# A change to a kernel

A Trainium2 kernel in raw Bass. Each change is traced through the code before it is run; then its result is given, and at the end why.

## The inputs

From the reference program:

~~~python
kernel_name = 'mk_xattn_ffn_d1_seqx_r4_57e658'
~~~

The reference program's inputs, by name, type and shape:

~~~text
x: float32 [4, 512, 256]
ctx_1024: float32 [4, 1601, 256]
L0_xattn_Wq: float32 [256, 256]
L0_xattn_bq: float32 [256]
L0_xattn_Wk: float32 [256, 256]
L0_xattn_bk: float32 [256]
L0_xattn_Wv: float32 [256, 256]
L0_xattn_bv: float32 [256]
L0_xattn_Wo: float32 [256, 256]
L0_xattn_bo: float32 [256]
L0_ffn_gate_w: float32 [8, 256]
L0_ffn_w_up: float32 [8, 768, 256]
L0_ffn_w_down: float32 [8, 256, 384]
L0_ffn_sg_gate: float32 [384, 256]
L0_ffn_sg_up: float32 [384, 256]
L0_ffn_sg_down: float32 [256, 384]
~~~

## The kernel

This version passes the check below. Parts that the changes do not touch are left out, as marked.

~~~python
from contextlib import ExitStack
import concourse.bass as bass
from concourse import mybir
P = 128
F32 = mybir.dt.float32
F32R = mybir.dt.float32r
BF16 = mybir.dt.bfloat16
I32 = mybir.dt.int32
ALU = mybir.AluOpType
ACT = mybir.ActivationFunctionType
AX = mybir.AxisListType
NUM_HEADS = 16
# ... lines 13 to 15 left out
DMA = 16
def build(nc, x, ctxT, wqT, bq, wkT, bk, wvT, bv, woT, bo, gwT, wupT, wdnT, sgT, suT, sdT, out):
    B, S, D = x.shape
    H = NUM_HEADS
    DK = D // H
    HG = P // 32
    NG = H // HG
    HH = P // DK
    C = D // P
    QT = S // P
    N = B * S
    T = N // P
    E = gwT.shape[1]
    HALF = sgT.shape[1]
    M = HALF // P
# ... lines 31 to 39 stand in the diff
    ROWS = DK * len(Q_PART)
    assert S == 512 and D == 256 and H == 2 * HH and ROWS == 96
    with ExitStack() as ctx:
        def sb(name, shape, dt=F32):
# ... lines 44 to 52 stand in the diff
        xs_all = sb("x_res", [P, T, D])
        wdn = sb("w_down", [P, M, E * D])
        wsg = sb("w_sg", [P, C, HALF])
        wsu = sb("w_su", [P, C, HALF])
        wsd = sb("w_sd", [P, M, D])
        gw = sb("gate_w", [P, C, E])
        ident = sb("ident", [P, P])
        identb = sb("identb", [P, P], BF16)
# ... lines 61 to 73 stand in the diff
        mean = sb("mean", [P, T])
        rstd = sb("rstd", [P, T])
        std = sb("std", [P, T])
        credit = sb("credit", [P, 2])
        KB = 256
        REGION = 140 * KB
        with nc.sbuf_tensor("attention", [P, REGION], F32) as attention:
            pass
        MOE = 39 * KB
# ... lines 83 to 89 stand in the diff
        with nc.sbuf_tensor("wup", [P, C, E * 2 * HALF], F32) as wup:
            pass
        wup_lo = sb("wup_lo", [P, C, E * 2 * HALF], F32R)
        region, size, used = [attention], [REGION], [0]
        def part(words):
            lo = used[0]
            used[0] += words
            assert used[0] <= size[0], used[0] / KB
            return region[0][:, lo:lo + words]
# ... lines 99 to 119 left out
        wq = part(C * D).rearrange("p (c n) -> p c n", c=C)
        wk = part(C * D).rearrange("p (c n) -> p c n", c=C)
        wv = part(C * D).rearrange("p (c n) -> p c n", c=C)
        wo = part(C * D).rearrange("p (c n) -> p c n", c=C)
        bv_bc = part(D)
        bo_bc = part(D)
# ... lines 126 to 135 stand in the diff
        TE = T * E
        parts_of(moe, C * N)
        e_x = part(2 * D).rearrange("p (a d) -> p a d", a=2)
        e_sg = part(2 * HALF).rearrange("p (a d) -> p a d", a=2)
# ... lines 140 to 148 stand in the diff
        lg, io, io8, oh1, oh2, ra, rb, rslot = (te() for _ in range(8))
        selb = part(TE // 2).bitcast(BF16).rearrange("p (t e) -> p t e", e=E)
        m1, m2, i1, i2, dl, ex, sm = (part(T) for _ in range(7))
        k128 = part(E * T).rearrange("p (e k) -> p e k", e=E)
        upto = part(E * E).rearrange("p (a b) -> p a b", a=E)
        tot, tiles_of, ends, base = (part(E) for _ in range(4))
        ee = part(E * E).rearrange("p (a b) -> p a b", a=E)
# ... lines 156 to 167 stand in the diff
            ("val_ready", "part1_ready", "rem_ready", "part2_ready", "parts_ready"))
        rows_in = [sem("rows_in0"), sem("rows_in1")]
        mpart_step, mparts_ready, max_in = (sem(n) for n in
            ("mpart_step", "mparts_ready", "max_in"))
        bo_added = sem("bo_added")
        pv_full, pv_free = sem("pv_full"), sem("pv_free")
        a_full, a_free, b_full, b_free = sem("a_full"), sem("a_free"), sem("b_full"), sem("b_free")
# ... lines 175 to 192 stand in the diff
            return 1 if k < 2 else min(HG, 512 // (S - k * P))
        R_JOBS = [(k, h, heads_in_pair(k)) for k in range(QT - 1, -1, -1) for h in range(0, HG, heads_in_pair(k))]
        A_GRP = len(R_JOBS)
# ... lines 196 to 207 left out
        assert [n for kind, n in SLOT if kind == "R"] == list(range(A_GRP))
        assert [n for kind, n in SLOT if kind == "S"] == list(range(S_N))
# ... lines 210 to 217 left out
        assert B == 4
        assert A_PER % 2 == 0 and B_PER % 3 == 0 and B_SLOT % 3 == 0
        def bank(par):
            return Bk[:, (par - B) % 3, :]
# ... lines 222 to 228 stand in the diff
        block = ctx.enter_context(nc.Block())
        @block.sync
        def _(sp):
            x_t = x.rearrange("b (k p) d -> b p k d", p=P)
            def load_x(b):
                sp.dma_start(xs_all[:, b * QT:(b + 1) * QT, :], x_t[b]).then_inc(ld_x[b], DMA)
            def load_ctx(b, done):
                sp.dma_start(cT[:, :, b * S:(b + 1) * S],
                             ctxT[b].rearrange("(c p) n -> p c n", p=P)[:, :, 0:S]).then_inc(done, DMA)
# ... lines 238 to 252 left out
            def stack(half, u):
                for a, (dst, order) in enumerate(((qstack, Q_PART), (kstack, K_PART))):
                    sp.wait_ge(parts_ready, 2 * u + a + 1)
                    for j, part_of in enumerate(order):
                        sp.dma_start(dst[DK * j:DK * (j + 1), half, :, :],
                                     parts[:, a, part_of, :]).then_inc(rows_in[half], DMA)
            def max_rows(g, n):
                sp.wait_ge(b_free, n + 1)
                h = g % 2 * HG
# ... lines 262 to 271 stand in the diff
                if not final:
                    sp.wait_ge(a_full, A_PRO + b * A_PER - 1)
                    sp.dma_start(cV, ctxT[bass.ds(b + 1, 1)].rearrange("o (c p) n -> p (o c) n", p=P)[:, :, 0:S]
# ... lines 275 to 281 stand in the diff
                if final:
# ... lines 283 to 339 stand in the diff
            g.memset(ident[:], 0.0).then_inc(pads, 1)
            pool.wait_ge(pads, 1)
            g.affine_select(out=ident[:], in_=ident[:], compare_op=ALU.not_equal, fill=1.0, base=0,
                            pattern=[[-1, P]], channel_multiplier=1).then_inc(consts, 1)
# ... lines 344 to 348 left out
            g.affine_select(out=identb[:], in_=identb[:], compare_op=ALU.not_equal, fill=1.0, base=0,
                            pattern=[[-1, P]], channel_multiplier=1).then_inc(consts, 1)
            g.affine_select(out=maskb[:], in_=maskb[:], compare_op=ALU.is_ge, fill=MASKED, base=0,
                            pattern=[[-1, P]], channel_multiplier=1).then_inc(consts, 1)
            g.affine_select(out=beforeb[:], in_=beforeb[:], compare_op=ALU.is_ge, fill=1.0, base=0,
                            pattern=[[-1, P]], channel_multiplier=1).then_inc(consts, 1)
            pool.wait_ge(consts, 4)
            g.memset(kstack[ROWS:P], 1.0).then_inc(fills, 1)
# ... lines 357 to 365 stand in the diff
            pool.wait_ge(xs_ready, B)
            g.tensor_tensor(xs_all[:], xs_all[:],
                            bo_bc.rearrange("p (o d) -> p o d", o=1).to_broadcast([P, T, D]),
                            ALU.add).then_inc(bo_added, 1)
            def pool_turn(signal, count):
                pool.wait_ge(signal, count)
                pool.sem_inc(pool_turns)
            def remainders(u):
                for a in range(2):
                    pool_turn(part1_ready, 2 * u + a + 1)
                    g.tensor_tensor(rem[:, a, :], val[:, a, :], parts[:, a, 0, :], ALU.subtract).then_inc(rem_ready, 1)
            def part3(u):
                for a in range(2):
                    pool_turn(part2_ready, 2 * u + a + 1)
                    g.tensor_tensor(parts[:, a, 2, :], rem[:, a, :], parts[:, a, 1, :],
                                    ALU.subtract).then_inc(parts_ready, 1)
            def mask_group(n, last=False, split=None):
                if split is not None:
                    remainders(split)
                for k in range(QT):
# ... lines 386 to 390 left out
                    g.affine_select(out=diag, in_=diag, compare_op=ALU.is_ge, fill=0.0, base=0,
                                    pattern=[[0, HG], [1, P]], channel_multiplier=-1).then_inc(p_masked, 1)
# ... lines 393 to 399 left out
            g.iota(io, [[0, T], [1, E]], base=0, channel_multiplier=0,
                   allow_small_or_imprecise_dtypes=True).then_inc(rconsts, 1)
            g.iota(io8, [[0, T], [1, E]], base=E, channel_multiplier=0,
                   allow_small_or_imprecise_dtypes=True).then_inc(rconsts, 1)
            g.iota(k128, [[0, E], [P, T]], base=0, channel_multiplier=0,
                   allow_small_or_imprecise_dtypes=True).then_inc(rconsts, 1)
            g.iota(tio, [[1, NT], [0, E]], base=0, channel_multiplier=0,
                   allow_small_or_imprecise_dtypes=True).then_inc(rconsts, 1)
            g.memset(upto, 1.0).then_inc(rconsts, 1)
# ... lines 409 to 434 stand in the diff
            def ln_transposes(b):
                pe.wait_ge(xs_ready, b + 1)
                for c in range(C):
                    for j in range(QT):
                        last = tr(Bk[:, 2 * LN_PAIR[b] + c, j * P:(j + 1) * P],
                                  xs[b % 2][:, j, c * P:(c + 1) * P], ident[:])
                last.then_inc(b_full, 1)
            def rowmax_scores(g, j, n, par):
# ... lines 443 to 446 left out
                for i in range(heads):
                    h = g % 2 * HG + h0 + i
                    dst = pair(A, par)[:, i // in_bank, i % in_bank * w:(i % in_bank + 1) * w]
# ... lines 450 to 470 left out
            def probs_v(g, count, k):
                if k == 0:
                    pe.wait_ge(pv_free, count)
                pe.wait_ge(p_masked, count * QT + k + 1)
# ... lines 475 to 508 left out
            pe.wait_ge(fills, 3)
# ... lines 510 to 520 left out
            def slot(g, count, n_b, par_b, rows=None, projection=None, wait_rows=None,
# ... lines 522 to 528 left out
                for kind, j in SLOT:
# ... lines 530 to 533 left out
                    elif kind == "S":
                        if j == 0:
                            pe.wait_ge(max_in, DMA * (count + 1))
# ... lines 537 to 543 left out
            def ln2_transposes(b):
                pe.wait_ge(xs_ready, B + b + 1)
# ... lines 546 to 551 left out
            def logits(b):
                if b == 0:
                    pe.wait_ge(ld_moe, DMA * (4 + M))
# ... lines 555 to 567 left out
            def batch(b, final):
                n_a, par_a = A_PRO + b * A_PER, A_PRO
                n_b, par_b = B_ATT + b * B_PER, B_ATT
                count = b * NG
# ... lines 572 to 577 left out
                for g in range(1, NG):
# ... lines 579 to 581 left out
                    rows = None if final and g == 3 else (n_a, par_a)
                    slot(g, count + g, n_b, par_b, rows, projection, wait_rows)
# ... lines 584 to 597 left out
                pe.wait_ge(pv_free, count + NG)
# ... lines 599 to 626 left out
                for k in range(QT):
                    for c in range(C):
                        last = mm(pair(A, par_a)[:, k // 2, (k % 2) * D:(k % 2 + 1) * D],
                                  attnT[:, c, k * P:(k + 1) * P], wo[:, c, :], start=c == 0, stop=c == C - 1)
                last.then_inc(a_full, 1)
                if not final:
                    pe.wait_ge(a_free, n_a)
# ... lines 634 to 643 stand in the diff
                    last.then_inc(s_up, 1)
            def shared_down(b):
                pe.wait_ge(s_yfree, b + 1)
                for m in range(M):
                    pe.wait_ge(s_h, b * M + m + 1)
                    for j in range(QT):
                        last = mm(Bk[:, 2 + j // 2, (j % 2) * D:(j % 2 + 1) * D], sg[:, m, j * P:(j + 1) * P],
                                  wsd[:, m, :], start=m == 0 and j % 2 == 0, stop=m == M - 1,
                                  skip_group_check=True)
                last.then_inc(s_y, 1)
# ... lines 654 to 664 left out
            rank = Bk[:, 2, 0:TE].rearrange("p (t e) -> p t e", e=E)
            mm(rank, beforeb[:], selb, start=True, stop=False, skip_group_check=True)
            for s in range(1, T):
                mm(rank[:, s:T, :], onesb[:], selb[:, 0:T - s, :], start=False, stop=s == T - 1,
                   skip_group_check=True)
            for t in range(T):
# ... lines 671 to 679 stand in the diff
                for c in range(C):
                    last = tr(Bk[:, 0, c * P:(c + 1) * P], e_x[:, a, c * P:(c + 1) * P], ident[:])
                last.then_inc(e_xt, 1)
            def expert(t):
                return pe.value_load(expert_of[0:1, bass.ds(t, 1)], min_val=0, max_val=E - 1)
            def up(t, a, e):
                pe.wait_ge(e_xTr, t + 1)
                for i in range(2):
                    for c in range(C):
                        cols = bass.ds(e * (2 * HALF) + i * HALF, HALF)
                        dst = A[:, 2 * a + i, 0:HALF]
# ... lines 691 to 699 left out
            def down(t, a, e, load=None):
                pe.wait_ge(e_hTr, t + 1)
                pe.wait_ge(e_yr, t + 1)
                for m in range(M):
                    last = mm(Bk[:, 2, 0:D], e_hT[:, a, m, :], wdn[:, m, bass.ds(e * D, D)],
                              start=m == 0, stop=m == M - 1)
                    if m == 1 and load is not None:
                        e_next = expert(load)
# ... lines 708 to 713 stand in the diff
            pe.wait_ge(e_in[1], DMA)
            pe.wait_ge(e_xTr, 1)
            rows_t(1)
# ... lines 717 to 723 stand in the diff
            with pe.Fori(0, (NT - 3) // 2) as i:
                t = 2 * i + 1
                for a in (1, 0):
                    pe.wait_ge(e_hTr, t)
                    hidden_t(t, a)
                    e_down = expert(t - 1)
                    pe.wait_ge(e_in[a], DMA * (i + (2 if a else 3)))
# ... lines 731 to 734 left out
            e_last = [expert(t) for t in range(NT - 3, NT)]
            pe.wait_ge(e_hTr, NT - 2)
            hidden_t(NT - 2, 1)
            down(NT - 3, 0, e_last[0])
            pe.wait_ge(e_hTr, NT - 1)
# ... lines 740 to 750 stand in the diff
            def deviations(i, lo, hi):
                act.wait_ge(ln_step, 5 * (i + 1))
# ... lines 753 to 764 left out
            def ln_copy(b):
                act.wait_ge(b_full, LN_JOB[b] + 1)
                copy(xnT[:, :, b * S:(b + 1) * S], pair(Bk, LN_PAIR[b])).then_inc(b_free, 1)
# ... lines 768 to 790 left out
            def ln2_copies(b):
                for c in range(C):
                    n = B_LN2[b] + c
                    act.wait_ge(b_full, n + 1)
                    copy(xn2T[:, c, b * S:(b + 1) * S], bank(n)).then_inc(b_free, 1)
            def p_v(g, count):
                act.wait_ge(pv_full, count + 1)
                copy(oT[:, g, :], pv_bank).then_inc(pv_free, 1)
            def batch(b, final):
                n, par = B_ATT + b * B_PER, B_ATT
                n_a = A_PRO + b * A_PER
                count = b * NG
# ... lines 803 to 833 left out
            ln2_copies(2)
            logits_copy(0)
# ... lines 836 to 855 stand in the diff
                act.wait_ge(e_xt, t + 1)
                copy(e_xT_hi[:, a], Bk[:, 0, 0:C * P].rearrange("p (c n) -> p c n", c=C)).then_inc(e_xhi, 1)
            def silu(t, a):
                act.wait_ge(e_up, t + 1)
                nc.scalar.activation(e_sg[:, a, :], A[:, 2 * a, 0:HALF], ACT.Silu).then_inc(e_sgr, 1)
            def hidden_t(t, a):
                act.wait_ge(e_ht, t + 1)
                copy(e_hT[:, a], Bk[:, 1, 0:M * P].rearrange("p (c n) -> p c n", c=M)).then_inc(e_hTr, 1)
# ... lines 864 to 870 left out
            with act.Fori(0, (NT - 3) // 2) as i:
# ... lines 872 to 875 left out
                hidden_t(t + 1, 0)
                rows_t(t + 3, 0)
# ... lines 878 to 885 stand in the diff
            def moments(i, lo, hi, seen):
                me, mo, qe, qo = (stats[:, lo:hi, k] for k in (1, 4, 2, 5))
                mean_, a, c = mean[:, lo:hi], st_a[:, lo:hi], st_c[:, lo:hi]
                dve.wait_ge(st_done, seen)
                v.tensor_tensor(mean_, me, mo, ALU.add).then_inc(ln_step, 1)
                v.tensor_tensor(c, qe, qo, ALU.add).then_inc(ln_step, 1)
                v.tensor_tensor(a, me, mo, ALU.subtract).then_inc(ln_step, 1)
                dve.wait_ge(ln_step, 5 * i + 3)
                v.scalar_tensor_tensor(out=a, in0=a, scalar=0.25, in1=a, op0=ALU.mult,
                                       op1=ALU.mult).then_inc(ln_step, 1)
                v.tensor_scalar(mean_, mean_, 0.5, None, ALU.mult).then_inc(mean_done, 1)
                v.tensor_scalar(c, c, 1.0 / D, EPS, ALU.mult, ALU.add).then_inc(mean_done, 1)
                dve.wait_ge(ln_step, 5 * i + 4)
                dve.wait_ge(mean_done, 3 * i + 2)
                v.tensor_tensor(a, a, c, ALU.add).then_inc(ln_step, 1)
# ... lines 901 to 909 left out
            def statistics(b):
                dve.wait_ge(ld_x[b], DMA)
                for j in range(QT):
                    v.bn_stats(stats[:, b * QT + j, :], xs_all[:, b * QT + j, :]).then_inc(st_done, 1)
# ... lines 914 to 919 left out
            def remainders(u):
                for a in range(2):
                    dve.wait_ge(part1_ready, 2 * u + a + 1)
                    v.tensor_tensor(rem[:, a, :], val[:, a, :], parts[:, a, 0, :], ALU.subtract).then_inc(rem_ready, 1)
# ... lines 924 to 930 left out
            normalised(0, lambda j: xs[0][:, j:j + 1, :]).then_inc(xs_ready, 1)
# ... lines 932 to 936 left out
            def add_v(n, par):
# ... lines 938 to 940 left out
                v.tensor_tensor(vaug[:, :, :, 0:DK], vv, bb, ALU.add).then_inc(a_free, 1)
            dve.wait_ge(fills, 3)
# ... lines 943 to 947 left out
            normalised(1, lambda j: xs[1][:, j:j + 1, :]).then_inc(xs_ready, 1)
            def rowmax(j, n, par):
                k, h, heads = R_JOBS[j]
                dve.wait_ge(a_full, n + 1)
                if k:
                    src = pair(A, par)[:, :, 0:heads // 2 * (k + 1) * P].rearrange("p a (h n) -> p a h n",
                                                                                 h=heads // 2)
                    dst = mneg[:, k, h:h + heads].rearrange("p (a h) -> p a h", a=2)
                else:
                    src = pair(A, par)[:, 0, :].rearrange("p (h n) -> p h n", h=HG)
                    dst = mneg[:, k, :]
                v.tensor_reduce(dst, src, AX.X, ALU.max, negate=True).then_inc(a_free, 1)
            def max_parts(n, g_count):
# ... lines 961 to 964 left out
                v.tensor_tensor(mrem, mneg, mparts[:, :, 0, :], ALU.subtract).then_inc(mpart_step, 1)
# ... lines 966 to 968 left out
                v.tensor_tensor(mparts[:, :, 2, :], mrem, mparts[:, :, 1, :], ALU.subtract).then_inc(mparts_ready, 1)
            for g in range(2):
# ... lines 971 to 978 left out
                if g == 0:
                    for b in range(2, B):
                        dve.wait_ge(b_full, LN_JOB[b - 2] + 1)
                        normalised(b, lambda j: xs[b % 2][:, j:j + 1, :]).then_inc(xs_ready, 1)
            def batch(b, final):
# ... lines 984 to 995 left out
                if final:
                    moments(2, 0, T - QT, 2 * T - QT)
                    normalised(0, ln2_row(0)).then_inc(xs_ready, 1)
                    normalised(1, ln2_row(1)).then_inc(xs_ready, 1)
                for i in range(2):
# ... lines 1001 to 1005 left out
                    v.tensor_tensor(attn[:, 2 * i:2 * i + 2, :].rearrange("p k (h i) -> p k h i", h=H),
                                    o[:, :, :, 0:DK],
                                    rci.rearrange("p k (h o) -> p k h o", o=1).to_broadcast([P, 2, H, DK]),
                                    ALU.mult).then_inc(a_free, 1)
# ... lines 1010 to 1013 left out
                if final:
                    normalised(2, ln2_row(2)).then_inc(xs_ready, 1)
                dve.wait_ge(a_full, n + 1)
                rows = xs_all[:, bass.ds(b * QT, QT), :]
                v.tensor_tensor(rows, pair(A, par).rearrange("p a (k d) -> p (a k) d", k=2), rows,
                                ALU.add).then_inc(a_free, 1)
                dve.wait_ge(a_free, n + 1)
                for j in range(QT):
                    v.bn_stats(stats[:, bass.ds(b * QT + j, 1), :],
                               xs_all[:, bass.ds(b * QT + j, 1), :]).then_inc(st_done, 1)
# ... lines 1024 to 1030 left out
            normalised(3, ln2_row(3)).then_inc(xs_ready, 1)
            steps = [0]
            def link(ins):
                steps[0] += 1
                ins.then_inc(route, 1)
                dve.wait_ge(route, steps[0])
# ... lines 1037 to 1048 stand in the diff
                rows = xs_all[:, bass.ds(b * QT, QT), :]
                v.tensor_tensor(rows, Bk[:, 2:4, :].rearrange("p a (k d) -> p (a k) d", k=2), rows,
                                ALU.add).then_inc(s_yfree, 1)
            link(v.tensor_reduce(m1, lg, AX.X, ALU.max))
            link(v.tensor_tensor(ra, lg, over_e(m1), ALU.is_equal))
            link(v.scalar_tensor_tensor(out=ra, in0=ra, scalar=-float(E), in1=io8, op0=ALU.mult, op1=ALU.add))
            link(v.tensor_reduce(i1, ra, AX.X, ALU.min))
            link(v.tensor_tensor(oh1, io, over_e(i1), ALU.is_equal))
            link(v.scalar_tensor_tensor(out=rb, in0=oh1, scalar=LOWEST, in1=lg, op0=ALU.mult, op1=ALU.add))
            link(v.tensor_reduce(m2, rb, AX.X, ALU.max))
            link(v.tensor_tensor(ra, rb, over_e(m2), ALU.is_equal))
            link(v.scalar_tensor_tensor(out=ra, in0=ra, scalar=-float(E), in1=io8, op0=ALU.mult, op1=ALU.add))
# ... lines 1061 to 1070 stand in the diff
            link(v.tensor_tensor(ee, tiles_of.rearrange("p (o e) -> p o e", o=1).to_broadcast([P, E, E]), upto,
# ... lines 1072 to 1094 stand in the diff
                for i in SPLIT_AT[b]:
                    dve.wait_ge(up_hi, i + 1)
                    v.tensor_tensor(piece(wup_lo, i), piece(wup, i), piece(wup_hi, i),
                                    ALU.subtract).then_inc(up_lo, 1)
            def rows_lo(t, a):
                dve.wait_ge(e_xhi, t + 1)
                v.tensor_tensor(e_xT_lo[:, a], Bk[:, 0, 0:C * P].rearrange("p (c n) -> p c n", c=C),
                                e_xT_hi[:, a], ALU.subtract).then_inc(e_xTr, 1)
# ... lines 1103 to 1119 stand in the diff
            hidden(1, 1)
            rows_lo(2, 0)
            hidden(2, 0)
# ... lines 1123 to 1161 stand in the diff
    import numpy as np
    import concourse.bacc as bacc
# ... lines 1164 to 1189 left out
~~~

## The check

Each version is built for the chip and then run in the instruction-level simulator with its race detector on. The run must end, and the outputs must be finite and agree with the reference within bounds. A version can fail by a data race, a semaphore race, a deadlock, NaN or inf, wrong values, a read of memory that it has not written, or a refusal by the build. The simulator fills memory that was never written with NaN and refuses most reads of bytes that still belong to an earlier tile.

## Change 1, to the kernel above

~~~diff
--- before.py
+++ after.py
@@ -31,9 +31,9 @@
     TOP_K = 2
     NT = (TOP_K * N + E * (P - 1)) // P
     NT += 1 - NT % 2
-    N_SHARED_1 = B - 1
-    Z = NT // (4 * (B - 1) + 1)
-    assert NT == Z * (4 * (B - 1) + 1) and M == B - 1
+    assert M == B - 1
+    NJ = TOP_K * T
+    NCOL = 5
     SCALE = float(DK) ** -0.5
     Q_PART = (0, 0, 1, 1, 0, 2)
     K_PART = (0, 1, 0, 1, 2, 0)
@@ -44,9 +44,8 @@
             return ctx.enter_context(nc.sbuf_tensor(name, shape, dt))
         def sem(name):
             return ctx.enter_context(nc.semaphore(name))
-        XW = D + 2
-        xg = nc.dram_tensor("x_by_slot", (NT * P, XW), F32, kind="Internal").ap()
-        yc = nc.dram_tensor("y_by_choice", (3 * N + P, D), F32, kind="Internal").ap()
+        xn_d = nc.dram_tensor("normed_rows", (N + P, D), F32, kind="Internal").ap()
+        acc = nc.dram_tensor("sum_rows", (N + P, D), F32, kind="Internal").ap()
         A = ctx.enter_context(nc.psum_tensor("set_a", [P, 4, 512], F32))
         Bk = ctx.enter_context(nc.psum_tensor("set_b", [P, 4, 512], F32))
         pv_bank = Bk[:, 3, :]
@@ -61,13 +60,9 @@
         maskb = sb("maskb", [P, P], BF16)
         beforeb = sb("beforeb", [P, P], BF16)
         onesb = sb("onesb", [P, P], BF16)
-        slots = sb("slots", [P, TOP_K, T], I32)
-        wts = sb("wts", [P, TOP_K, T])
         expert_of = sb("expert_of", [P, NT], I32)
-        expert_f = sb("expert_f", [P, NT])
-        e_who = sb("e_who", [P, 2, 2])
-        e_second = sb("e_second", [P, 2])
-        e_dst = sb("e_dst", [P, 2], I32)
+        token_of = sb("token_of", [P, NT], I32)
+        weight_of = sb("weight_of", [P, NT])
         stats = sb("stats", [P, T, 6])
         st_a = sb("st_a", [P, T])
         st_c = sb("st_c", [P, T])
@@ -83,7 +78,7 @@
         moe = sb("moe", [P, MOE])
         e_xT_hi = sb("e_xT_hi", [P, 2, C, P], F32R)
         e_xT_lo = sb("e_xT_lo", [P, 2, C, P], F32R)
-        ROUTER = 10 * KB
+        ROUTER = 34 * KB
         with nc.sbuf_tensor("router", [P, ROUTER], F32) as router:
             pass
         wup_hi = sb("wup_hi", [P, C, E * 2 * HALF], F32R)
@@ -126,10 +121,10 @@
         rc = part(QT * H).rearrange("p (k h) -> p k h", k=QT)
         bqc = part(2)
         bkc = part(2)
-        zeros = part(XW)
+        zeros = part(D)
         xs = [attn, attnT.rearrange("p c (k d) -> p (c k) d", d=D)]
         parts_of(moe, MOE)
-        xn2 = part(T * XW).rearrange("p (t d) -> p t d", t=T)
+        xn2 = part(T * D).rearrange("p (t d) -> p t d", t=T)
         xn2T = part(C * N).rearrange("p (c n) -> p c n", c=C)
         sg = part(M * S).rearrange("p (m n) -> p m n", m=M)
         lgT = [sg[0:E, b % M, :] for b in range(B)]
@@ -140,9 +135,6 @@
         e_h = part(2 * HALF).rearrange("p (a d) -> p a d", a=2)
         e_hT = part(2 * M * P).rearrange("p (a c n) -> p a c n", a=2, c=M)
         e_y = part(2 * D).rearrange("p (a d) -> p a d", a=2)
-        NYB = 4
-        yb = [xn2T[:, 0, a * S:(a + 1) * S].rearrange("p (k d) -> p k d", k=TOP_K) for a in range(3)]
-        yb += [xn2T[:, 1, 0:S].rearrange("p (k d) -> p k d", k=TOP_K)]
         parts_of(router, ROUTER)
         def te():
             return part(TE).rearrange("p (t e) -> p t e", e=E)
@@ -156,12 +148,28 @@
         tio = part(NT * E).rearrange("p (t e) -> p t e", e=E)
         tcmp = part(NT * E).rearrange("p (t e) -> p t e", e=E)
         tnum = part(NT)
-        slotf = part(TOP_K * T).rearrange("p (k t) -> p k t", k=TOP_K)
+        expert_f = part(NT)
+        tok = part(NT)
+        slotf = part(NJ).rearrange("p (k t) -> p k t", k=TOP_K)
+        slot_hi = part(NJ).bitcast(I32).rearrange("p (k t) -> p k t", k=TOP_K)
+        slot_lo = part(NJ).rearrange("p (k t) -> p k t", k=TOP_K)
+        own_lo = part(NJ).rearrange("p (k t) -> p k t", k=TOP_K)
+        wts = part(NJ).rearrange("p (k t) -> p k t", k=TOP_K)
+        wrem = part(NJ).rearrange("p (k t) -> p k t", k=TOP_K)
+        wpart = part(3 * NJ // 2).bitcast(BF16).rearrange("p (i k t) -> p i k t", i=3, k=TOP_K)
+        io_slot = part(P // 2).bitcast(BF16)
+        io_tile = part(NT)
+        row_of = part(NJ).rearrange("p (k t) -> p k t", k=TOP_K)
+        io_p = part(1)
+        io_np = part(1)
+        in_tile = part(NJ * NT // 2).bitcast(BF16).rearrange("p (j t) -> p j t", j=NJ)
+        at_slot = part(NJ * P // 2).bitcast(BF16).rearrange("p (j i) -> p j i", j=NJ)
+        at_tile = part(NJ * NCOL * NT // 2).bitcast(BF16).rearrange("p (j c t) -> p j c t", j=NJ, c=NCOL)
         ld_x = [sem(f"ld_x{b}") for b in range(B)]
         ld_k, ld_q, ld_ctx, ld_v, ld_o, ld_cv, ld_moe, ld_up = (sem(n) for n in
             ("ld_k", "ld_q", "ld_ctx", "ld_v", "ld_o", "ld_cv", "ld_moe", "ld_up"))
-        xg_zeroed = sem("xg_zeroed")
         consts, pads, fills, pad_rows = sem("consts"), sem("pads"), sem("fills"), sem("pad_rows")
+        xn_stored, acc_stored = sem("xn_stored"), sem("acc_stored")
         st_done, ln_step, std_ready, xs_ready = sem("st_done"), sem("ln_step"), sem("std_ready"), sem("xs_ready")
         mean_done = sem("mean_done")
         val_ready, part1_ready, rem_ready, part2_ready, parts_ready = (sem(n) for n in
@@ -175,18 +183,16 @@
         p_masked, rc_ready, pool_turns = sem("p_masked"), sem("rc_ready"), sem("pool_turns")
         lt_full, lt_read, lg_read, logits_full, route, d_ready, ex_ready, sel_ready = (sem(n) for n in
             ("lt_full", "lt_read", "lg_read", "logits_full", "route", "d_ready", "ex_ready", "sel_ready"))
-        rank_full, slots_ready = sem("rank_full"), sem("slots_ready")
-        rconsts, scattered, experts_known = sem("rconsts"), sem("scattered"), sem("experts_known")
+        rank_full, rank_read = sem("rank_full"), sem("rank_read")
+        rconsts, experts_known = sem("rconsts"), sem("experts_known")
+        hot_built, hot_full, lists_ready = sem("hot_built"), sem("hot_full"), sem("lists_ready")
         s_up, s_sg, s_h, s_y, s_yfree = (sem(n) for n in ("s_up", "s_sg", "s_h", "s_y", "s_yfree"))
         e_in = [sem("e_in0"), sem("e_in1")]
-        who_in = [sem("who_in0"), sem("who_in1")]
-        second, dst_ready = sem("second"), sem("dst_ready")
-        e_out = [sem("e_out0"), sem("e_out1")]
+        added = sem("added")
         up_hi, up_lo, wts_ready, e_xhi = (sem(n) for n in ("up_hi", "up_lo", "wts_ready", "e_xhi"))
         e_xt, e_xTr, e_up, e_sgr, e_hr, e_ht, e_hTr, e_yf, e_yr = (sem(n) for n in
             ("e_xt", "e_xTr", "e_up", "e_sgr", "e_hr", "e_ht", "e_hTr", "e_yf", "e_yr"))
-        y_in = [sem(f"y_in{i}") for i in range(NYB)]
-        comb1, comb2, stored = sem("comb1"), sem("comb2"), sem("stored")
+        stored = sem("stored")
         def heads_in_pair(k):
             return max(2, min(HG, 1024 // ((k + 1) * P)) & ~1)
         def heads_in_bank(k):
@@ -222,7 +228,7 @@
         def pair(bank_set, n):
             return bank_set[:, n % 2 * 2:n % 2 * 2 + 2, :]
         SPLITS = 8
-        SPLIT_AT = [range(0, 4), range(4, SPLITS)] + [()] * (N_SHARED_1 - 2)
+        SPLIT_AT = [(), (), range(0, 4), range(4, SPLITS)]
         def piece(w, i):
             cut = C * E * 2 * HALF // SPLITS
             return w[:].rearrange("p c n -> p (c n)")[:, i * cut:(i + 1) * cut]
@@ -262,10 +268,6 @@
                 sp.dma_start(qstack[ROWS:ROWS + 3, g // 2, h:h + HG, :], mrows[0:3 * HG, :]).then_inc(max_in, DMA)
             stack(0, 0)
             stack(1, 1)
-            def zero_rows(piece):
-                sp.dma_start(xg[bass.ds(piece * Z * P, Z * P), :].rearrange("(t p) d -> p t d", p=P),
-                             zeros.rearrange("p (o d) -> p o d", o=1).to_broadcast([P, Z, XW])
-                             ).then_inc(xg_zeroed, DMA)
             max_rows(0, MAX_0)
             def batch(b, final):
                 n_b = B_ATT + b * B_PER
@@ -275,7 +277,6 @@
                                  ).then_inc(ld_cv, DMA)
                 max_rows(2, n_b + MAX_AT)
                 if not final:
-                    zero_rows(4 * b + 1)
                     sp.wait_ge(b_full, n_b + B_SLOT)
                     stack(0, 2 * b + 2)
                 max_rows(3, n_b + B_SLOT + MAX_AT)
@@ -283,57 +284,34 @@
                     for w, w_dram in ((wsg, sgT), (wsu, suT), (wsd, sdT), (gw, gwT)):
                         sp.dma_start(w[:], w_dram.rearrange("(c p) n -> p c n", p=P)).then_inc(ld_moe, DMA)
                 else:
-                    zero_rows(4 * b + 2)
-                    zero_rows(4 * b + 3)
                     max_rows(0, n_b + 2 * B_SLOT + MAX_AT)
-                    zero_rows(4 * b + 4)
                     sp.wait_ge(b_full, n_b + 3 * B_SLOT)
                     stack(1, 2 * b + 3)
                     max_rows(1, n_b + 3 * B_SLOT + MAX_AT)
                     sp.dma_start(wdn[:, bass.ds(b, 1), :], wdnT[bass.ds(b * P, P)].rearrange("p (o n) -> p o n", o=1)
                                  ).then_inc(ld_moe, DMA)
-            sp.wait_ge(pad_rows, 1)
-            zero_rows(0)
+            sp.wait_ge(fills, 3)
+            for rows in (xn_d, acc):
+                sp.dma_start(rows[N:N + P, :], zeros).then_inc(pad_rows, DMA)
             max_rows(1, B_GRP0 + MAX_AT)
             with sp.Fori(0, B - 1) as b:
                 batch(b, False)
             batch(B - 1, True)
+            def rows_of(dram, b):
+                return dram[b * S:(b + 1) * S].rearrange("(k p) d -> p k d", p=P)
+            for b in range(B - 1):
+                sp.wait_ge(xs_ready, B + b + 1)
+                sp.dma_start(rows_of(xn_d, b), xn2[:, b * QT:(b + 1) * QT, :]).then_inc(xn_stored, DMA)
             sp.wait_ge(a_free, A_ALL)
             for c in range(C):
                 sp.dma_start(wup[:, c, :], wupT[c * P:(c + 1) * P]).then_inc(ld_up, DMA)
-            xg_t = xg.rearrange("(t p) d -> t p d", p=P)
-            sp.wait_ge(scattered, DMA * TOP_K * T)
-            for a in range(2):
-                sp.dma_start(e_x[:, a, :], xg_t[a][:, 0:D]).then_inc(e_in[a], DMA)
-            for a in range(2):
-                sp.dma_start(e_who[:, a, :], xg_t[a][:, D:XW]).then_inc(who_in[a], DMA)
-            for t in range(2, 5):
-                sp.wait_ge(e_xt, t - 1)
-                sp.dma_start(e_x[:, t % 2, :], xg_t[t][:, 0:D]).then_inc(e_in[t % 2], DMA)
-            with sp.Fori(0, (NT - 5) // 2) as i:
-                for a in (1, 0):
-                    t = 2 * i + (1 if a else 2)
-                    sp.wait_ge(e_xt, t + 3)
-                    sp.dma_start(e_x[:, a, :], xg[bass.ds((t + 4) * P, P), 0:D]).then_inc(e_in[a], DMA)
-                    sp.wait_ge(dst_ready, t)
-                    sp.dma_start(e_who[:, 1 - a, :], xg[bass.ds((t + 1) * P, P), D:XW]).then_inc(who_in[1 - a], DMA)
-            for t in range(NT - 3, NT):
-                sp.wait_ge(dst_ready, t - 1)
-                sp.dma_start(e_who[:, t % 2, :], xg_t[t][:, D:XW]).then_inc(who_in[t % 2], DMA)
-            def results_in(t):
-                sp.dma_start(yb[t % NYB], yc[0:TOP_K * N].rearrange("(k t p) d -> t p k d", k=TOP_K, p=P)[t]
-                             ).then_inc(y_in[t % NYB], DMA)
-            for a in range(2):
-                sp.wait_ge(e_out[a], DMA * ((NT - a + 1) // 2))
-            o_t = out.rearrange("b (k p) d -> (b k) p d", p=P)
-            for t in range(NYB):
-                results_in(t)
-            for t in range(T):
-                sp.wait_ge(comb2, t + 1)
-                sp.dma_start(o_t[t], xs_all[:, t, :]).then_inc(stored, DMA)
-                if t + NYB < T:
-                    results_in(t + NYB)
-            sp.wait_ge(stored, DMA * T)
+            for b in range(B):
+                sp.wait_ge(s_yfree, b + 2)
+                sp.dma_start(rows_of(acc, b), xs_all[:, b * QT:(b + 1) * QT, :]).then_inc(acc_stored, DMA)
+            sp.wait_ge(added, DMA * NT)
+            sp.dma_start(out.rearrange("b (k p) d -> (b k) (p d)", p=P),
+                         acc[0:N].rearrange("(t p) d -> t (p d)", p=P)).then_inc(stored, DMA)
+            sp.wait_ge(stored, DMA)
         @block.gpsimd
         def _(pool):
             g = nc.gpsimd
@@ -357,9 +335,6 @@
             pool.wait_ge(fills, 1)
             g.memset(zeros, 0.0).then_inc(fills, 1)
             g.memset(vaug, 1.0).then_inc(fills, 1)
-            pool.wait_ge(fills, 2)
-            g.iota(zeros[:, D:D + 1], [[0, 1]], base=2 * N, channel_multiplier=1,
-                   allow_small_or_imprecise_dtypes=True).then_inc(pad_rows, 1)
             g.memset(credit[:, 0:1], 0.0).then_inc(s_yfree, 1)
             g.memset(credit[:, 1:2], 0.0).then_inc(e_yr, 1)
             pool.wait_ge(ld_o, DMA * 2)
@@ -409,26 +384,33 @@
             pool.wait_ge(rconsts, 5)
             g.affine_select(out=upto, in_=upto, compare_op=ALU.is_ge, fill=0.0, base=0,
                             pattern=[[1, E], [-1, E]], channel_multiplier=0).then_inc(rconsts, 1)
-            g.iota(xn2[:, :, D:D + 1], [[P, T], [0, 1]], base=0, channel_multiplier=1,
-                   allow_small_or_imprecise_dtypes=True).then_inc(rconsts, 1)
-            pool.wait_ge(rconsts, 7)
-            pool.wait_ge(xg_zeroed, DMA * (NT // Z))
-            pool.wait_ge(slots_ready, TOP_K)
-            for t in range(T):
-                for k in range(TOP_K):
-                    g.indirect_dma_start(xg, bass.IndirectOffsetOnAxis(slots[:, k, t:t + 1], 0),
-                                         xn2[:, t, :], None).then_inc(scattered, DMA)
-            def rows_out(t, a, before):
-                if before is not None:
-                    pool.wait_ge(*before)
-                pool.wait_ge(dst_ready, t + 1)
+            def count(dst, pattern, base, per_partition):
+                g.iota(dst, pattern, base=base, channel_multiplier=per_partition,
+                       allow_small_or_imprecise_dtypes=True).then_inc(rconsts, 1)
+            count(io_slot, [[1, P]], 0, 0)
+            count(io_tile, [[1, NT]], 0, 0)
+            count(row_of, [[0, TOP_K], [P, T]], -N, 0)
+            count(io_p, [[0, 1]], 0, 1)
+            count(io_np, [[0, 1]], N, 1)
+            pool.wait_ge(pad_rows, 2 * DMA)
+            pool.wait_ge(xn_stored, DMA * B)
+            pool.wait_ge(lists_ready, 1)
+            def rows_in_tile(t):
+                g.indirect_dma_start(e_x[:, t % 2, :], None, xn_d,
+                                     bass.IndirectOffsetOnAxis(token_of[:, t:t + 1], 0)).then_inc(e_in[t % 2], DMA)
+            def add_rows(t):
+                pool.wait_ge(added, DMA * t)
                 pool_turn(e_yr, t + 2)
-                g.indirect_dma_start(yc, bass.IndirectOffsetOnAxis(e_dst[:, a:a + 1], 0),
-                                     e_y[:, a, :], None).then_inc(e_out[a], DMA)
-            rows_out(0, 0, None)
-            with pool.Fori(0, (NT - 1) // 2) as i:
-                rows_out(2 * i + 1, 1, (e_out[0], DMA * (i + 1)))
-                rows_out(2 * i + 2, 0, (e_out[1], DMA * (i + 1)))
+                g.indirect_dma_start(acc, bass.IndirectOffsetOnAxis(token_of[:, t:t + 1], 0),
+                                     e_y[:, t % 2, :], None, compute_op=ALU.add).then_inc(added, DMA)
+            for t in range(2):
+                rows_in_tile(t)
+            pool.wait_ge(acc_stored, DMA * B)
+            for t in range(NT):
+                if t + 2 < NT:
+                    pool_turn(e_xt, t + 1)
+                    rows_in_tile(t + 2)
+                add_rows(t)
         @block.tensor
         def _(pe):
             mm, tr = nc.tensor.matmul, nc.tensor.transpose
@@ -634,10 +616,13 @@
             with pe.Fori(0, B - 1) as b:
                 batch(b, False)
             batch(B - 1, True)
-            gu = [(A[:, 0, :], A[:, 1, :]), (A[:, 2, :], A[:, 3, :]), (Bk[:, 0, :], Bk[:, 1, :])]
+            gu = [(A[:, 0, :], A[:, 1, :]), (A[:, 2, :], A[:, 3, :])]
             def shared_up(b, lo=0, hi=M):
                 for m in range(lo, hi):
-                    for w, dst in zip((wsg, wsu), gu[m]):
+                    n = b * M + m
+                    if n > 1:
+                        pe.wait_ge(s_h, n - 1)
+                    for w, dst in zip((wsg, wsu), gu[n % 2]):
                         for c in range(C):
                             last = mm(dst, w[:, c, m * P:(m + 1) * P], xn2T[:, c, bass.ds(b * S, S)],
                                       start=c == 0, stop=c == C - 1)
@@ -671,9 +656,16 @@
                 last = mm(Bk[:, 3, 0:E], onesb[:], selb[:, t, :], start=t == 0, stop=t == T - 1)
             last.then_inc(rank_full, 1)
             shared_up(0, 1)
-            pe.wait_ge(slots_ready, TOP_K)
+            pe.wait_ge(rank_read, 2)
             shared_down(0)
-            for b in range(1, N_SHARED_1):
+            shared_up(1)
+            pe.wait_ge(hot_built, 1)
+            for j in range(NJ):
+                last = mm(Bk[:, 0, 0:NCOL * NT], at_slot[:, j, :],
+                          at_tile[:, j, :, :].rearrange("p c t -> p (c t)"), start=j == 0, stop=j == NJ - 1)
+            last.then_inc(hot_full, 1)
+            shared_down(1)
+            for b in range(2, B):
                 shared_up(b)
                 shared_down(b)
             def rows_t(a):
@@ -708,6 +700,7 @@
                 last.then_inc(e_yf, 1)
                 return e_next if load is not None else None
             pe.wait_ge(up_lo, SPLITS)
+            pe.wait_ge(s_h, B * M)
             pe.wait_ge(experts_known, 1)
             pe.wait_ge(e_in[0], DMA)
             rows_t(0)
@@ -717,7 +710,7 @@
             up(0, 0, expert(0))
             up(1, 1, expert(1))
             hidden_t(0, 0)
-            pe.wait_ge(s_yfree, N_SHARED_1 + 1)
+            pe.wait_ge(s_yfree, B + 1)
             pe.wait_ge(e_in[0], 2 * DMA)
             rows_t(0)
             up(2, 0, expert(2))
@@ -740,11 +733,6 @@
             hidden_t(NT - 1, 0)
             down(NT - 2, 1, e_last[1])
             down(NT - 1, 0, e_last[2])
-            pe.wait_ge(e_hTr, NT)
-            pe.wait_ge(e_yr, NT + 1)
-            for b in range(N_SHARED_1, B):
-                shared_up(b)
-                shared_down(b)
         @block.scalar
         def _(act):
             copy = lambda o, i: nc.scalar.activation(o, i, ACT.Copy)
@@ -836,20 +824,23 @@
             logits_copy(1)
             deviations(3, T - QT, T)
             logits_copy(2)
+            act.wait_ge(xs_ready, 2 * B)
+            nc.scalar.dma_start(xn_d[(B - 1) * S:N].rearrange("(k p) d -> p k d", p=P),
+                                xn2[:, (B - 1) * QT:T, :]).then_inc(xn_stored, DMA)
             ln2_copies(3)
             logits_copy(3)
             act.wait_ge(d_ready, 1)
             nc.scalar.activation(ex, dl, ACT.Exp).then_inc(ex_ready, 1)
-            gate = [A[:, 0, :], A[:, 2, :], Bk[:, 0, :]]
+            gate = [A[:, 0, :], A[:, 2, :]]
             def shared_silu(b):
                 for m in range(M):
                     act.wait_ge(s_up, b * M + m + 1)
-                    nc.scalar.activation(sg[:, m, :], gate[m], ACT.Silu).then_inc(s_sg, 1)
-            for b in range(N_SHARED_1):
+                    nc.scalar.activation(sg[:, m, :], gate[(b * M + m) % 2], ACT.Silu).then_inc(s_sg, 1)
+            for b in range(B):
                 shared_silu(b)
-                if b == 0:
+                if b == 1:
                     act.wait_ge(ld_up, DMA * C)
-                    act.wait_ge(wts_ready, 1)
+                    act.wait_ge(lists_ready, 1)
                 for i in SPLIT_AT[b]:
                     copy(piece(wup_hi, i), piece(wup, i)).then_inc(up_hi, 1)
             def rows_t(t, a):
@@ -878,8 +869,6 @@
                 silu(t + 3, 0)
             hidden_t(NT - 2, 1)
             hidden_t(NT - 1, 0)
-            for b in range(N_SHARED_1, B):
-                shared_silu(b)
         @block.vector
         def _(dve):
             v = nc.vector
@@ -1037,12 +1026,12 @@
             def over_e(col):
                 return col.rearrange("p (t o) -> p t o", o=1).to_broadcast([P, T, E])
             dve.wait_ge(logits_full, 1)
-            dve.wait_ge(rconsts, 6)
+            dve.wait_ge(rconsts, 11)
             v.tensor_copy(lg, A[:, 2, 0:TE].rearrange("p (t e) -> p t e", e=E)).then_inc(lg_read, 1)
             dve.wait_ge(lg_read, 1)
             def shared_h(b, m):
                 dve.wait_ge(s_sg, b * M + m + 1)
-                up_ = (A[:, 1, :], A[:, 3, :], Bk[:, 1, :])[m]
+                up_ = (A[:, 1, :], A[:, 3, :])[(b * M + m) % 2]
                 v.tensor_tensor(sg[:, m, :], up_, sg[:, m, :], ALU.mult).then_inc(s_h, 1)
             def shared_y(b):
                 dve.wait_ge(s_y, b + 1)
@@ -1061,10 +1050,11 @@
             link(v.tensor_reduce(i2, ra, AX.X, ALU.min))
             link(v.tensor_tensor(oh2, io, over_e(i2), ALU.is_equal))
             v.tensor_tensor(dl, m2, m1, ALU.subtract).then_inc(d_ready, 1)
-            link(v.tensor_copy(xn2[:, :, D + 1:D + 2], i1.rearrange("p (t o) -> p t o", o=1)))
             v.tensor_tensor(selb, oh1, oh2, ALU.add).then_inc(sel_ready, 1)
+            shared_h(0, 0)
             dve.wait_ge(rank_full, 1)
-            link(v.tensor_copy(tot, Bk[:, 3, 0:E]))
+            v.tensor_copy(tot, Bk[:, 3, 0:E]).then_inc(rank_read, 1)
+            dve.wait_ge(rank_read, 1)
             link(v.tensor_tensor(k128, tot.rearrange("p (e o) -> p e o", o=1).to_broadcast([P, E, T]), k128,
                                  ALU.is_gt))
             link(v.tensor_reduce(tiles_of, k128, AX.X, ALU.add))
@@ -1072,23 +1062,60 @@
                                  ALU.mult))
             link(v.tensor_reduce(ends, ee, AX.X, ALU.add))
             link(v.tensor_tensor(base, ends, tiles_of, ALU.subtract))
-            link(v.scalar_tensor_tensor(
+            v.scalar_tensor_tensor(
                 out=rslot, in0=base.rearrange("p (o e) -> p o e", o=1).to_broadcast([P, T, E]), scalar=float(P),
-                in1=Bk[:, 2, 0:TE].rearrange("p (t e) -> p t e", e=E), op0=ALU.mult, op1=ALU.add))
+                in1=Bk[:, 2, 0:TE].rearrange("p (t e) -> p t e", e=E), op0=ALU.mult, op1=ALU.add
+                ).then_inc(rank_read, 1)
+            dve.wait_ge(rank_read, 2)
             link(v.tensor_tensor(tcmp, ends.rearrange("p (o e) -> p o e", o=1).to_broadcast([P, NT, E]), tio,
                                  ALU.is_le))
             link(v.tensor_reduce(tnum, tcmp, AX.X, ALU.add))
-            link(v.tensor_scalar(expert_f[:], tnum, float(E - 1), None, ALU.min))
-            v.tensor_copy(expert_of[:], expert_f[:]).then_inc(experts_known, 1)
+            link(v.tensor_scalar(expert_f, tnum, float(E - 1), None, ALU.min))
+            v.tensor_copy(expert_of[:], expert_f).then_inc(experts_known, 1)
             for k, oh in enumerate((oh1, oh2)):
                 link(v.tensor_tensor(oh, oh, rslot, ALU.mult))
                 link(v.tensor_reduce(slotf[:, k, :], oh, AX.X, ALU.add))
-                v.tensor_copy(slots[:, k, :], slotf[:, k, :]).then_inc(slots_ready, 1)
+            shared_h(0, 1)
+            link(v.tensor_scalar(slot_hi, slotf, 1.0 / P, -0.5 + 0.5 / P, ALU.mult, ALU.add))
+            link(v.scalar_tensor_tensor(out=slot_lo, in0=slot_hi, scalar=-float(P), in1=slotf,
+                                        op0=ALU.mult, op1=ALU.add))
+            v.tensor_scalar(own_lo, slot_lo, -1.0, io_p, ALU.mult, ALU.add)
+            def per_row(col):
+                return col.rearrange("p k (t o) -> p (k t) o", o=1).to_broadcast([P, NJ, NT])
+            link(v.tensor_tensor(in_tile, per_row(slot_hi),
+                                 io_tile.rearrange("p (o t) -> p o t", o=1).to_broadcast([P, NJ, NT]),
+                                 ALU.is_equal))
+            v.tensor_tensor(at_tile[:, :, 0, :], in_tile, per_row(row_of), ALU.mult)
+            v.tensor_tensor(at_tile[:, :, 1, :], in_tile, per_row(own_lo), ALU.mult)
+            shared_h(0, 2)
             dve.wait_ge(ex_ready, 1)
             link(v.tensor_scalar(sm, ex, 1.0, None, ALU.add))
             link(v.reciprocal(wts[:, 0, :], sm))
-            v.tensor_tensor(wts[:, 1, :], ex, wts[:, 0, :], ALU.mult).then_inc(wts_ready, 1)
-            for b in range(N_SHARED_1):
+            link(v.tensor_tensor(wts[:, 1, :], ex, wts[:, 0, :], ALU.mult))
+            link(v.tensor_copy(wpart[:, 0], wts))
+            link(v.tensor_tensor(wrem, wts, wpart[:, 0], ALU.subtract))
+            link(v.tensor_copy(wpart[:, 1], wrem))
+            link(v.tensor_tensor(wpart[:, 2], wrem, wpart[:, 1], ALU.subtract))
+            for i in range(3):
+                v.tensor_tensor(at_tile[:, :, 2 + i, :], in_tile, per_row(wpart[:, i]), ALU.mult)
+            shared_y(0)
+            def hot_slots(js):
+                for j in js:
+                    k, t = divmod(j, T)
+                    last = v.tensor_scalar(at_slot[:, j, :], io_slot, slot_lo[:, k, t:t + 1], None, ALU.is_equal)
+                return last
+            hot_slots(range(0, T))
+            shared_h(1, 0)
+            hot_slots(range(T, NJ)).then_inc(hot_built, 1)
+            shared_h(1, 1)
+            shared_h(1, 2)
+            dve.wait_ge(hot_full, 1)
+            lists = Bk[:, 0, 0:NCOL * NT].rearrange("p (c t) -> p t c", c=NCOL)
+            link(v.tensor_reduce(tok, lists[:, :, 0:2], AX.X, ALU.add))
+            v.tensor_reduce(weight_of[:], lists[:, :, 2:NCOL], AX.X, ALU.add)
+            v.tensor_scalar(token_of[:], tok, io_np, None, ALU.add).then_inc(lists_ready, 1)
+            shared_y(1)
+            for b in range(2, B):
                 for m in range(M):
                     shared_h(b, m)
                 shared_y(b)
@@ -1103,17 +1130,12 @@
             def hidden(t, a):
                 dve.wait_ge(e_sgr, t + 1)
                 v.tensor_tensor(e_h[:, a, :], A[:, 2 * a + 1, 0:HALF], e_sg[:, a, :], ALU.mult).then_inc(e_hr, 1)
-            def result(t, a, i, wait=True):
+            def result(t, a, wait=True):
                 if wait:
-                    dve.wait_ge(e_out[a], DMA * i)
-                dve.wait_ge(who_in[a], DMA * (i + 1))
-                v.tensor_scalar(e_second[:, a:a + 1], e_who[:, a, 1:2], expert_f[:, bass.ds(t, 1)], float(N),
-                                ALU.not_equal, ALU.mult).then_inc(second, 1)
-                dve.wait_ge(second, t + 1)
-                v.tensor_tensor(e_dst[:, a:a + 1], e_second[:, a:a + 1], e_who[:, a, 0:1],
-                                ALU.add).then_inc(dst_ready, 1)
+                    dve.wait_ge(added, DMA * (t - 1))
                 dve.wait_ge(e_yf, t + 1)
-                v.tensor_copy(e_y[:, a, :], Bk[:, 2, 0:D]).then_inc(e_yr, 1)
+                v.tensor_scalar(e_y[:, a, :], Bk[:, 2, 0:D], weight_of[:, bass.ds(t, 1)], None,
+                                ALU.mult).then_inc(e_yr, 1)
             rows_lo(0, 0)
             rows_lo(1, 1)
             hidden(0, 0)
@@ -1123,39 +1145,17 @@
             def pair_of_tiles(i, wait):
                 t = 2 * i + 1
                 rows_lo(t + 2, 1)
-                result(t - 1, 0, i, wait)
+                result(t - 1, 0, wait)
                 hidden(t + 2, 1)
                 rows_lo(t + 3, 0)
-                result(t, 1, i, wait)
+                result(t, 1, wait)
                 hidden(t + 3, 0)
             pair_of_tiles(0, False)
             with dve.Fori(1, (NT - 3) // 2) as i:
                 pair_of_tiles(i, True)
-            result(NT - 3, 0, (NT - 3) // 2)
-            result(NT - 2, 1, (NT - 3) // 2)
-            result(NT - 1, 0, (NT - 1) // 2)
-            def combine(t):
-                dve.wait_ge(y_in[t % NYB], DMA * (t // NYB + 1))
-                row = xs_all[:, t, :]
-                v.scalar_tensor_tensor(out=row, in0=yb[t % NYB][:, 0, :], scalar=wts[:, 0, t:t + 1], in1=row,
-                                       op0=ALU.mult, op1=ALU.add).then_inc(comb1, 1)
-                dve.wait_ge(comb1, t + 1)
-                v.scalar_tensor_tensor(out=row, in0=yb[t % NYB][:, 1, :], scalar=wts[:, 1, t:t + 1], in1=row,
-                                       op0=ALU.mult, op1=ALU.add).then_inc(comb2, 1)
-            t = 0
-            for b in range(N_SHARED_1, B):
-                for m in range(M):
-                    shared_h(b, m)
-                    combine(t)
-                    combine(t + 1)
-                    t += 2
-            for t in range(t, N_SHARED_1 * QT):
-                combine(t)
-            for b in range(N_SHARED_1, B):
-                shared_y(b)
-            dve.wait_ge(s_yfree, B + 1)
-            for t in range(N_SHARED_1 * QT, T):
-                combine(t)
+            result(NT - 3, 0)
+            result(NT - 2, 1)
+            result(NT - 1, 0)
 def kernel(x, ctx_1024, L0_xattn_Wq, L0_xattn_bq, L0_xattn_Wk, L0_xattn_bk, L0_xattn_Wv, L0_xattn_bv,
            L0_xattn_Wo, L0_xattn_bo, L0_ffn_gate_w, L0_ffn_w_up, L0_ffn_w_down, L0_ffn_sg_gate,
            L0_ffn_sg_up, L0_ffn_sg_down):
~~~

### Trace

**Step 1. The diff, in order.**
- Constants: `NJ = TOP_K * T`, `NCOL = 5`; the Z assertions go.
- DRAM: `xg`, `yc` become `xn_d`, `acc`, each N+P rows of D.
- SBUF: `slots`, `e_who`, `e_dst` go; `token_of`, `weight_of` arrive; `expert_f`, `wts` move into `router`, which grows from 10 to 34 KiB.
- `zeros` and `xn2` lose two columns; `yb` goes; new router parts up to `at_tile`.
- Semaphores: new `xn_stored`, `acc_stored`, `rank_read`, `hot_built`, `hot_full`, `lists_ready`, `added`; the `who_in`, `e_out`, `y_in` families go.
- `SPLIT_AT` moves to batches 2 and 3.
- SP: pad rows, stores of `xn2` and `xs_all`, one output copy; the loads of `e_x` go.
- Pool: five iotas, then gathers and accumulating scatters on one queue.
- PE: `gu` has two pairs with an `s_h` wait; a list matmul in `Bk[:, 0]`; all shared batches before the experts.
- ACT: `gate` has two banks, one DMA store, a `lists_ready` wait.
- DVE: lists of tokens and weights, `result` scales, `combine` goes.

**Step 2. Sizes.** B = 4, S = 512 give N = 2048, T = 16. The old assertion NT = 13·Z fits E = 8: (4096 + 1016)//128 = 39. In router words: eight `te` 1024, `selb` 64, seven columns 112, `k128` 128, `upto` 64, four 32, `ee` 64, `tio` and `tcmp` 624, three NT 117, six NJ-sized 192 (`row_of` apart), `wpart` 48, `io_slot` 64, `io_tile` 39, `row_of` 32, two 2, `in_tile` 624, `at_slot` 2048, `at_tile` 3120. The total is 8398 of 8704, so it fits. The list matmul has 5·39 = 195 columns, within one bank.

**Step 3. List arithmetic.** For slot 128h + l, `slot_hi` receives h + l/128 − 0.5 + 1/256, between h − 0.496 and h + 0.496, which a nearest-rounding conversion turns into h. The Trainium skill does not say how the conversion rounds. `row_of` is a multiple of 128 down to −2048 and `own_lo` lies in −127..127; both are exact in bf16. The token is 128t − N + (p − l) + (N + l) = 128t + p. Empty slots give N + p, the pad rows. The three bf16 parts of a weight keep fp32 closely.

**Step 4. Does `wup_hi` overwrite live router data?** `router` is released before `wup_hi` is allocated, so they share bytes. ACT at b == 1 does `act.wait_ge(lists_ready, 1)`, and pieces are copied only from b = 2. `lists_ready` comes after `hot_full`, hence after PE's reads of `at_slot` and `at_tile`. `expert_of`, `token_of` and `weight_of` are outside. That closes the overlay.

**Step 5. Shared experts.** For n = 2 PE waits `s_h` ≥ 1, and DVE runs `shared_h(0, 0)` before `rank_full`. For n = 5 it waits `s_h` ≥ 4, met by `shared_h(1, 0)`, which precedes the `hot_built` increment. `shared_down(0)` writes banks 2 and 3 only after `pe.wait_ge(rank_read, 2)`. Trip n = 11 waits `s_h` ≥ 10, met by `shared_h(3, 0)`. No cycle appears here. `rconsts` reaches 5 + 1 + 5 = 11, as DVE waits.

**Step 6. `e_x` over `xn2`.** `parts_of(moe, C * N)` places `e_x` at the start of `moe`, on `xn2`. Pool waits `xn_stored` ≥ 64, all four stores, before it gathers. The old bytes have been read by then.

**Step 7. DVE writes without their own increment.** `own_lo`, `at_tile` and most `at_slot` writes carry no semaphore; a later DVE instruction carries one. The skill's VectorE page calls a same-engine read-after-write unsafe without a semaphore; here `link` on `in_tile` follows `own_lo` and is waited for, and `hot_built` sits on the last `at_slot` write of a strict FIFO engine. A small doubt stays about whether the detector credits this.

**Step 8. The gather queue, run by hand.** Pool issues gathers 0 and 1, so `e_in[0]` = 16 and `e_in[1]` = 16. It waits `acc_stored` ≥ 64, which SP supplies after `s_yfree` = 5.
Loop t = 0: `pool_turn(e_xt, 1)` is met by tile 0's transposes; gather 2 raises `e_in[0]` to 32. Then `add_rows(0)`: `added` ≥ 0 holds, and `pool_turn(e_yr, t + 2)` waits `e_yr` ≥ 2.
Gather 3 comes only in loop t = 1, behind that wait.

**Step 9. Who raises `e_yr` to 2?** The credit memset gives 1. The only other increment is in `result`. DVE's order is `rows_lo(0, 0)`, `rows_lo(1, 1)`, `hidden(0, 0)`, `hidden(1, 1)`, `rows_lo(2, 0)`, `hidden(2, 0)`, then `pair_of_tiles(0, False)`. With t = 1 this begins with `rows_lo(t + 2, 1)`, tile 3, and only afterwards calls `result(t - 1, 0, wait)`, tile 0.
`rows_lo(3, 1)` waits `e_xhi` ≥ 4. ACT increments `e_xhi` once per tile after `act.wait_ge(e_xt, t + 1)`, so it needs `e_xt` ≥ 4.

**Step 10. Can PE transpose tile 3 early?** In its `Fori`, i = 0 and a = 1, PE runs `pe.wait_ge(e_in[a], DMA * (i + (2 if a else 3)))`, that is `e_in[1]` ≥ 32. Only gathers 1 and 3 raise `e_in[1]`, so it stands at 16 until gather 3. Could other lines supply it? SP's loads of `e_x`, which ran ahead on `e_xt` alone, were removed. The lines left out at 731 to 734 follow the wait on PE and cannot pass it.
The cycle is: Pool at `e_yr` ≥ 2 → DVE at `e_xhi` ≥ 4 → ACT at `e_xt` ≥ 4 → PE at `e_in[1]` ≥ 32 → gather 3 behind Pool's wait.

**Step 11. The remaining places.** The output copy waits `added` ≥ 16·39, which is never reached. The accumulating scatters are serialised by `pool.wait_ge(added, DMA * t)`, so repeated pad or token rows in different tiles do not clash. Within a tile one expert's tokens are distinct. `result` with wait uses `added` ≥ 16(t − 1), tile t − 2's scatter, which frees that `e_y` half.

**Step 12. Weighing.** The unlinked DVE writes and the conversion are only possible faults. The cycle in steps 8 to 10 depends on no timing: each engine stands at a wait whose increment lies behind another's. The forecast is that the run stops at the first expert tiles, with Pool waiting for tile 0's result and DVE waiting for tile 3's rows.

Verdict before the run: it deadlocks (chance of passing: 4 in 100).

### Result

The version deadlocked.

~~~text
DeadlockException: Deadlock detected!
simulate(): machine quiescent with 17 timeline(s) still parked — deadlock:
  core 0 I-231: parked on SemWait { wait: SyncWait { sync_type: semaphore, id: 165, ant_name: Some("added"), wait_mode: sem_ge_imm, wait_value: Some(624), wait_reg: None }, receive_overhead_ns: 0 }
  core 0 I-2558: parked on SemWait { wait: SyncWait { sync_type: semaphore, id: 164, ant_name: Some("e_in1"), wait_mode: sem_ge_reg, wait_value: None, wait_reg: Some("PE_tmp_2555") }, receive_overhead_ns: 29 }
  core 0 I-3379: parked on SemWait { wait: SyncWait { sync_type: semaphore, id: 170, ant_name: Some("e_xt"), wait_mode: sem_ge_reg, wait_value: None, wait_reg: Some("Activation_tmp_3376") }, receive_overhead_ns: 8 }
  core 0 I-4085: parked on SemWait { wait: SyncWait { sync_type: semaphore, id: 169, ant_name: Some("e_xhi"), wait_mode: sem_ge_imm, wait_value: Some(4), wait_reg: None }, receive_overhead_ns: 7 }
[cut]
~~~

## Trying a fix

Steps 8 to 10 found it: `e_xhi` at 4 is DVE's `rows_lo(3, 1)`, `e_xt` is ACT, `e_in1` is PE, and `added` at 624 is SP. Pool's line is cut. A repair must issue gather t + 3 before `add_rows(t)`, still behind the transposes freeing its buffer.

~~~diff
--- before.py
+++ after.py
@@ -407,8 +407,10 @@
                 rows_in_tile(t)
             pool.wait_ge(acc_stored, DMA * B)
+            pool_turn(e_xt, 1)
+            rows_in_tile(2)
             for t in range(NT):
-                if t + 2 < NT:
-                    pool_turn(e_xt, t + 1)
-                    rows_in_tile(t + 2)
+                if t + 3 < NT:
+                    pool_turn(e_xt, t + 2)
+                    rows_in_tile(t + 3)
                 add_rows(t)
         @block.tensor
~~~

Gather 3 now needs only `e_xt` ≥ 2 and precedes the wait for `result(0)`. Later, DVE needs tile t + 3 before `result(t)`, which is the new Pool order. Gather u waits `e_xt` ≥ u − 1, so tile u − 2 has left its buffer. All 39 tiles are gathered once. The left-out PE and ACT lines, the rounding of `slot_hi` and faults behind the deadlock remain the risks, judged smaller than the evidence for success. Chance of passing: 82 in 100.

The patched version passed the check.

The run confirms that issuing gather t + 3 before `add_rows(t)` removes the deadlock, and no second fault showed; the patched version was not run on a chip. The patch cures the fault and gives up nothing of the change: the count on `e_xt` still guards the buffer. "Gather 3 now needs only `e_xt` ≥ 2" is false: it also stands behind `pool.wait_ge(acc_stored, DMA * B)`. "A repair must issue gather t + 3 before `add_rows(t)`" is too strict: making the consumers give result t before they ask for tile t + 3 would also break this cycle, but it would mean reordering PE as well as DVE, because PE's wait on `e_in[1]` comes before anything in its loop that could serve tile 0's result.

## Why change 1 failed

The rule that decides the case comes from the code: each engine's stream is in order and its waits block, so a gather that the consumers need before they give a result must not stand behind a wait for that result. The old kernel was protected because SP loaded tiles 2 to 4 under `sp.wait_ge(e_xt, t - 1)`, before any wait on results. A chip would hang too (not run), since no engine can meet these waits.

The trace in hindsight. The verdict was right, and steps 8 to 10 decided it. Two wordings in step 10 are false. "Only gathers 1 and 3 raise `e_in[1]`": every odd tile's gather does, and 1 and 3 are the first two. "Ran ahead on `e_xt` alone" holds for tiles 2 to 5 (tile 5 is the first load in SP's old `Fori`); SP's loads from tile 6 on stood in order behind `dst_ready` waits. Neither touches the cycle. E = 8 in step 2 was inferred; the count of 39 tiles agrees with the result. The doubts of steps 3 and 7, conversion rounding and DVE writes without their own increment, stand in the patched version, so the check accepts them; that settles nothing for the chip.

To carry over. When loads move from their own queue onto one that also issues results, count all the tiles that the consumers read before they release the first result, that result's own tile included, and check that this many loads can be issued before the first wait on a result. Here the count is four, tiles 0 to 3, and change 1 issued three. The same must hold at each later result: no load that it needs may stand behind the wait for it.
